# A change to a kernel

A Trainium2 kernel in raw Bass. Each change is traced through the code before it is run; then its result is given, and at the end why.

## The inputs

From the reference program:

~~~python
kernel_name = 'mk_decoder_postln_d1_seqx_r8_18f8ac'
~~~

The reference program's inputs, by name, type and shape:

~~~text
x: float32 [4, 256, 256]
ctx_1024: float32 [4, 256, 128]
L0_attn_wq: float32 [256, 256]
L0_attn_wk: float32 [256, 256]
L0_attn_wv: float32 [256, 256]
L0_attn_wo: float32 [256, 256]
L0_attn_rel_pos: float32 [127, 8]
L0_xattn_in_proj_w: float32 [256, 128]
L0_xattn_conv_w: float32 [256, 1, 4]
L0_xattn_conv_b: float32 [256]
L0_xattn_x_proj_w: float32 [40, 256]
L0_xattn_dt_proj_w: float32 [256, 8]
L0_xattn_dt_proj_b: float32 [256]
L0_xattn_A_log: float32 [256, 16]
L0_xattn_D: float32 [256]
L0_ffn_Wr: float32 [256, 4]
L0_ffn_br: float32 [4]
L0_ffn_Wg: float32 [4, 256, 1024]
L0_ffn_Wu: float32 [4, 256, 1024]
L0_ffn_Wd: float32 [4, 1024, 256]
~~~

## The kernel

This version passes the check below. Parts that the changes do not touch are left out, as marked.

~~~python
from contextlib import ExitStack
import concourse.bass as bass
from concourse import mybir
F32 = mybir.dt.float32
BF16 = mybir.dt.bfloat16
F16 = mybir.dt.float16
I32 = mybir.dt.int32
U32 = mybir.dt.uint32
ALU = mybir.AluOpType
ACT = mybir.ActivationFunctionType
AX = mybir.AxisListType
P = 128
BATCH, SEQ, DM = 4, 256, 256
TOK = BATCH * SEQ
TT = TOK // P
KT = DM // P
HEADS, DH = 32, 8
HALF = 512
DC = 128
STATES, TAPS, RANK = 16, 4, 8
PAD = TAPS - 1
PB = PAD + SEQ
TABLE = 127
ROWS = 6 * DH
QUADS = HEADS // 4
VW = DH + 1
SPREAD = 2 * SEQ - 1
QB = P // 2
EXPERTS, DFF = 4, 1024
FT = DFF // P
SLOTS = TT + EXPERTS - 1
EPS = 1e-5
POOL_UNITS = 3 * STATES
KEEP_WARM = 60
LOG1P = [0.99999994, -0.499994934, 0.333190948, -0.24842976, 0.191059828, -0.136631951, 0.0782253519,
         -0.0295048691, 0.00523260189]
RSQRT_SEED = 0x5F3759DF
FAR = 2048
def decoder_layer(nc, x, ctx_in, wq, wk, wv, wo, rel_pos, in_proj_w, conv_w, conv_b, x_proj_w, dt_proj_w,
                  dt_proj_b, A_log, D, Wr, br, Wg, Wu, Wd, out):
    with ExitStack() as stack:
        def sb(name, shape, dt=F32):
            return stack.enter_context(nc.sbuf_tensor(name, shape, dt))
        def sem(name):
            return stack.enter_context(nc.semaphore(name))
        def dram(name, shape, dt):
            return nc.dram_tensor(name, shape, dt, kind="Internal").ap()
# ... lines 48 to 67 left out
        ARENA = 41 * 1024
        arena = sb("arena", [P, ARENA])
        top = [0]
        def carve(cols, *shape, dt=F32, rows=P):
            a = arena[0:rows, top[0]:top[0] + cols]
            top[0] += cols
            assert top[0] <= ARENA, top[0]
            if dt != F32:
                a = a.bitcast(dt)
            if len(shape) == 2:
                a = a.rearrange("p (a b) -> p a b", a=shape[0])
            if len(shape) == 3:
                a = a.rearrange("p (a b c) -> p a b c", a=shape[0], b=shape[1])
            return a
# ... lines 82 to 84 left out
        prob = [carve(4 * SEQ) for _ in range(4)]
# ... lines 86 to 100 left out
        late_at = weights_at + (EXPERTS + 1) * KT * DFF
        top[0] = late_at
        dts = carve(KT * TOK, KT, TOK)
        dtu_at = top[0]
        dtu = carve(KT * TOK, KT, TOK)
        bc3 = carve(TOK, 2, TOK, dt=BF16, rows=96)
        sel = carve(STATES * P // 2, STATES, P, dt=BF16, rows=96)
        tiles_at = top[0]
        dA = [carve(HALF, KT, SEQ) for _ in range(4)]
        dBu = [carve(HALF, KT, SEQ) for _ in range(2)]
        hst = [carve(HALF, KT, SEQ) for _ in range(4)]
        bcs = [carve(2 * SEQ, 2, SEQ) for _ in range(3)]
        gate_at = weights_end - 3 * KT * SEQ
        assert top[0] <= gate_at and gate_at >= weights_end - FT * DM
        top[0] = gate_at
        sg = carve(KT * SEQ, KT, SEQ)
        gated = carve(KT * SEQ, KT, SEQ)
        x2T = carve(KT * SEQ, KT, SEQ)
        top[0] = stacks_top // 2
        w_raw = carve(4 * KT * DM, 4 * KT, DM)
        top[0] = stacks_top // 2
# ... lines 122 to 192 left out
        xrow = carve(DM)
        xcur = carve(KT * P, KT, P)
        ge = carve(DFF)
        hcur = carve(DFF)
        hT = carve(FT * P, FT, P)
        zrow = carve(DM)
        assert top[0] <= weights_at
        rows_s = sb("rows_s", [P, SLOTS, DM])
        ps = stack.enter_context(nc.psum_tensor("ps", [P, 8, HALF], F32))
        ld_ctx = sem("ld_ctx")
        ld_x = sem("ld_x")
        ld_w = sem("ld_w")
        ld_misc = sem("ld_misc")
        consts = sem("consts")
        pe_fill = sem("pe_fill")
        act_evac = sem("act_evac")
        dve_evac = sem("dve_evac")
        conv_done = sem("conv_done")
        conv_tanh = sem("conv_tanh")
        u_ready = sem("u_ready")
        split_ready = sem("split_ready")
        dbu_ready = sem("dbu_ready")
        dbu_shared = sem("dbu_shared")
        row_order = sem("row_order")
        sp_exp = sem("sp_exp")
        hc_ready = sem("hc_ready")
        a_exp = sem("a_exp")
        dt_ready = sem("dt_ready")
        scan_in = sem("scan_in")
        bc_ready = sem("bc_ready")
        bc_taken = sem("bc_taken")
        da_ready = sem("da_ready")
        scanned = sem("scanned")
        y_added = sem("y_added")
        dve_mark = sem("dve_mark")
# ... lines 228 to 243 left out
        p_ready = sem("p_ready")
# ... lines 245 to 266 left out
        ge_ready = sem("ge_ready")
        h_ready = sem("h_ready")
# ... lines 269 to 275 left out
        F_CTX, F_INW, F_DTW, F_XIN, F_XT, F_WT, F_Q, F_V, F_LOW, F_DT, F_K, F_B, F_C = \
            0, 2, 3, 4, 8, 12, 16, 20, 24, 26, 30, 34, 36
        FILLS = 38
        DVE_FILLS = [F_INW] + list(range(F_Q, F_V)) + list(range(F_K, F_B))
        N_CTX = 9 * 16
        def wait_evac(eng, j):
            if j in DVE_FILLS:
                eng.wait_ge(dve_evac, DVE_FILLS.index(j) + 1)
            else:
                eng.wait_ge(act_evac, j + 1 - sum(i < j for i in DVE_FILLS))
        A_UNITS = {slot: [] for slot in [(0, -2), (0, -1)] + [(b, qd) for b in range(BATCH) for qd in range(QUADS)]}
        for b in range(BATCH):
            for i in range(32):
                if b == 0:
                    slot = (0, (-2, -2, -1, 0, 1)[i // 8 if i < 16 else 2 + (i - 16) // 6])
                else:
                    slot = (b - 1, i // 4 if i < 16 else 4 + (i - 16) // 6)
                A_UNITS[slot].append((b, i // 2, i % 2))
        A_DONE, count = {}, 0
        for slot in A_UNITS:
            for n, (b, pair, qt) in enumerate(A_UNITS[slot]):
                A_UNITS[slot][n] = (b, pair, qt, count)
                count += 1
                A_DONE[b, pair // 8] = count
        def quarter(units, i):
            return units[len(units) * i // 4:len(units) * (i + 1) // 4]
        END_BANKS = (7, 0, 1)
        def by_pool(m):
            return m % 4 == 3 and m < POOL_UNITS
        def wait_dbu(eng, m):
            if by_pool(m):
                eng.wait_ge(dbu_shared, m // 4 + 1)
            else:
                eng.wait_ge(dbu_ready, m + 1 - sum(by_pool(i) for i in range(m)))
        QKC = [(0, 0), (1, 0), (2, 0), (0, 1), (1, 1), (0, 2)]
        SCALE = float(DH) ** -0.5
        @block.sync
        def _(sp):
            sp.dma_start(ctx_tok, ctx_in.rearrange("b (t p) d -> p (b t) d", p=P)).then_inc(ld_ctx, 16)
            sp.dma_start(inw, in_proj_w.rearrange("(k p) d -> p k d", p=P)).then_inc(ld_ctx, 16)
            sp.dma_start(xpw, x_proj_w).then_inc(ld_ctx, 16)
            sp.dma_start(dtw, dt_proj_w.rearrange("(k p) r -> p k r", p=P)).then_inc(ld_ctx, 16)
            sp.dma_start(cw, conv_w.rearrange("(k p) o t -> p k (o t)", p=P)).then_inc(ld_ctx, 16)
# ... lines 319 to 329 left out
            sp.dma_start(br_s[:, :],
                         br.rearrange("(o e) -> o e", o=1).broadcast_to([P, EXPERTS])).then_inc(ld_misc, 16)
            sp.wait_ge(diag_ready, 1)
            sp.dma_start(diag_d, diag[:, 0:SPREAD]).then_inc(diag_out, 16)
# ... lines 334 to 343 left out
            for n, dst in enumerate((qp_d, kp_d)):
                for i in range(3):
                    sp.wait_ge(part_ready[n][i], 4 if i == 0 else 1)
                    sp.dma_start(dst[i].rearrange("(m p) t -> p m t", p=P), parts[n][i]).then_inc(part_out[i], 16)
            for i in range(3):
                sp.wait_ge(part_out[i], 32)
            def load_stack(b, hh):
                for c, (qi, ki) in enumerate(QKC):
                    lo = 64 * hh + DH * c
                    for st, src, i in ((qst, qp_d, qi), (kst, kp_d, ki)):
                        sp.dma_start(st[b % 2][lo:lo + DH, :, :],
                                     src[i][hh * P:(hh + 1) * P, b * SEQ:(b + 1) * SEQ]
                                     .rearrange("(h d) t -> d h t", d=DH)).then_inc(stack_in[b % 2][hh], 16)
            def send_max(b, hh):
                sp.wait_ge(m_ready[hh], b + 1)
                sp.dma_start(qst[b % 2][64 * hh + ROWS:64 * hh + ROWS + 1, :, :], negmT[hh]).then_inc(m_in[hh], 16)
# ... lines 360 to 368 left out
            def load_gate_up(dst, src, e):
                for k in range(KT):
                    sp.dma_start(dst[:, (e * KT + k) * DFF:(e * KT + k + 1) * DFF],
                                 src[e, k * P:(k + 1) * P, :]).then_inc(w_in, 16)
            early = [(wg_s, Wg, e) for e in range(EXPERTS)] + [(wu_s, Wu, 0)]
            def load_down(e):
                sp.dma_start(wd_s[:, e * FT * DM:(e + 1) * FT * DM].rearrange("p (k f) -> p k f", k=FT),
                             Wd[e].rearrange("(k p) f -> p k f", p=P)).then_inc(w_in, 16)
            def store_x2(b):
                sp.wait_ge(x2_ready, b + 1)
                sp.dma_start(x2_d.rearrange("(t p) c -> p t c", p=P)[:, 2 * b:2 * b + 2, :],
                             xres[:, 2 * b:2 * b + 2, :]).then_inc(x2_out, 16)
            for b in range(BATCH):
                if b >= 2:
                    store_x2(b - 2)
                for hh in range(2):
# ... lines 385 to 392 left out
                    if early:
                        load_gate_up(*early.pop(0))
            sp.wait_ge(y_added, STATES * BATCH)
            for e in range(1, EXPERTS):
                load_gate_up(wu_s, Wu, e)
# ... lines 398 to 405 left out
        def _(pool):
            g = nc.gpsimd
            order = [0]
            def link(ins):
                order[0] += 1
                ins.then_inc(pool_order, 1)
                pool.wait_ge(pool_order, order[0])
            link(g.memset(identf[:, :], 0.0))
            g.affine_select(out=identf[:, :], in_=identf[:, :], compare_op=ALU.not_equal, fill=1.0, base=0,
# ... lines 415 to 431 left out
            for buf in range(2):
                if buf:
                    pool.wait_ge(pe_fill, F_Q)
                for lo in (32, 96):
                    ins = g.memset(kst[buf][lo:lo + 32, :, :], 1.0)
# ... lines 437 to 440 left out
            for k in range(KT):
                pool.wait_ge(u_ready, k + 1)
                link(g.tensor_scalar(yT[:, k, :], u[:, k, :], dcol[:, k:k + 1], None, ALU.mult))
            def routing_constants():
                pool.wait_ge(b_scores, 4 * 3 * QUADS)
                link(g.iota(thr, pattern=[[P, TT]], base=0, channel_multiplier=0,
                            allow_small_or_imprecise_dtypes=True))
                link(g.iota(tile_no, pattern=[[1, SLOTS]], base=0, channel_multiplier=0,
                            allow_small_or_imprecise_dtypes=True))
                link(g.iota(iota16, pattern=[[1, SLOTS * P]], base=0, channel_multiplier=0,
                            allow_small_or_imprecise_dtypes=True))
                link(g.iota(tokg[:, :, 0], pattern=[[P, TT]], base=-FAR, channel_multiplier=1,
                            allow_small_or_imprecise_dtypes=True))
                link(g.memset(ones32, 1.0))
                link(g.memset(ones_b, 1.0))
                link(g.memset(ltri, 1.0))
                g.affine_select(out=ltri, in_=ltri, compare_op=ALU.is_gt, fill=0.0, base=0,
                                pattern=[[1, P]], channel_multiplier=-1).then_inc(consts, 1)
            for b in range(BATCH):
                cols = slice(b * SEQ, (b + 1) * SEQ)
                if b % 2 == 0:
                    wait_evac(pool, F_C + b // 2)
                link(g.tensor_tensor(bcf[:, :, cols], bcf[:, :, cols], bc3[:, :, cols], ALU.subtract))
                link(g.tensor_copy(bc3[32:64, :, cols], bcf[32:64, :, cols]))
                link(g.tensor_copy(bc3[64:96, :, cols], bcf[64:96, :, cols]))
                link(g.tensor_tensor(bc3[64:96, :, cols], bcf[64:96, :, cols], bc3[64:96, :, cols], ALU.subtract))
                if b:
                    pool.wait_ge(dt_ready, 1)
                    link(g.tensor_tensor(dtu[:, :, cols], dts[:, :, cols], u[:, :, cols], ALU.mult))
                pool.sem_inc(split_ready, 1)
            pool.wait_ge(scan_in, 1)
            for m in range(STATES * BATCH):
                b = m // STATES
                if m == 3 * STATES + 8:
                    routing_constants()
                if by_pool(m + 1):
                    n = m + 1
                    pool.wait_ge(bc_taken, n + 1)
                    if n >= 2:
                        pool.wait_ge(scanned, n + 3)
                    cols = slice(n // STATES * SEQ, (n // STATES + 1) * SEQ)
                    g.tensor_tensor(dBu[n % 2], dtu[:, :, cols], bcs[n % 3][:, 0:1, :].broadcast_to([P, KT, SEQ]),
                                    ALU.mult).then_inc(dbu_shared, 1)
                h = hst[m % 4]
                pool.wait_ge(scanned, m + 5)
                pool.wait_ge(bc_taken, m + 1)
                g.tensor_tensor(h, h, bcs[m % 3][:, 1, :].rearrange("p (o l) -> p o l", o=1).broadcast_to([P, KT, SEQ]),
                                ALU.mult).then_inc(hc_ready, 1)
                pool.wait_ge(hc_ready, m + 1)
                y = yT[:, :, b * SEQ:(b + 1) * SEQ]
                if m:
                    pool.wait_ge(y_added, m)
                g.tensor_tensor(y, y, h, ALU.add).then_inc(y_added, 1)
            def gather(s):
                g.indirect_dma_start(out=rows_s[:, s, :], out_offset=None, in_=x2_d,
                                     in_offset=bass.IndirectOffsetOnAxis(ap=idx[:, s:s + 1], axis=0),
                                     bounds_check=TOK - 1, oob_is_err=False).then_inc(rows_in[s], 16)
            def hand_row(s):
                pool.wait_ge(rows_in[s], 16)
                if s:
                    pool.wait_ge(xt_pe, s)
                g.tensor_copy(xrow, rows_s[:, s, :]).then_inc(xrow_ready, 1)
            def scatter(s):
                pool.wait_ge(row_ready, s + 2)
                g.indirect_dma_start(out=out.rearrange("b s d -> (b s) d"),
                                     out_offset=bass.IndirectOffsetOnAxis(ap=idx[:, s:s + 1], axis=0),
                                     in_=rows_s[:, s, :], in_offset=None,
                                     bounds_check=TOK - 1, oob_is_err=False).then_inc(out_done, 16)
            pool.wait_ge(x2_out, 16 * BATCH)
            pool.wait_ge(idx_ready, 1)
            for s in range(3):
                gather(s)
# ... lines 513 to 525 left out
        def _(pe):
            mm = nc.tensor.matmul
            def begin(j):
                if j >= 8:
                    wait_evac(pe, j - 8)
                return j % 8
# ... lines 532 to 537 left out
            R = RANK + 2 * STATES
# ... lines 539 to 571 left out
            def project_x(w, f):
                for m in range(KT):
                    for hf in range(2):
                        bank = begin(f + 2 * m + hf)
                        for k in range(KT):
                            last = mm(ps[:, bank, :], wT[:, w * KT + k, m * P:(m + 1) * P],
                                      xT[:, k, hf * HALF:(hf + 1) * HALF], start=(k == 0), stop=(k == KT - 1))
                        last.then_inc(pe_fill, 1)
# ... lines 580 to 589 left out
            def project_u(f, w, rows):
                for hf in range(2):
                    bank = begin(f + hf)
                    for k in range(KT):
                        last = mm(ps[0:rows, bank, :], w[:, k, :], u[:, k, hf * HALF:(hf + 1) * HALF],
                                  start=(k == 0), stop=(k == KT - 1))
                    last.then_inc(pe_fill, 1)
# ... lines 597 to 607 left out
            pe.wait_ge(hank_ready, 1)
            def keep_warm(count, bank=7):
                for _ in range(count):
                    mm(ps[:, bank, :], flip[:, :], hank_hi[:, :, :].rearrange("p q k -> p (q k)"), start=True,
                       stop=True)
            keep_warm(KEEP_WARM)
            wait_evac(pe, FILLS - 1)
            def spread(m):
                b, n = m // STATES, m % STATES
                if m:
                    pe.wait_ge(bc_taken, m)
                if n == 0:
                    pe.wait_ge(split_ready, b + 1)
                for i in range(2):
                    last = mm(ps[:, 5, i * SEQ:(i + 1) * SEQ], sel[:, n, :],
                              bc3[:, i, b * SEQ:(b + 1) * SEQ], start=True, stop=True)
                last.then_inc(bc_ready, 1)
            pe.wait_ge(hank_ready, 1)
            def scores_a(b, pair, qt, n):
                bank = n % 2
                hh, h0 = pair // 8, 2 * pair % 16
                if n >= 2:
                    pe.wait_ge(a_max, n - 1)
                lo = 64 * hh
                for i in range(2):
                    mm(ps[:, bank, i * SEQ:(i + 1) * SEQ], qst[b % 2][lo:lo + ROWS, h0 + i, qt * P:(qt + 1) * P],
                       kst[b % 2][lo:lo + ROWS, h0 + i, :], start=(i == 0), stop=False, skip_group_check=True)
                mm(ps[:, bank, :].rearrange("p (h k) -> p h k", h=2), flip[:, :],
                   hank_hi[:, qt:qt + 1, :].broadcast_to([P, 2, SEQ]), start=False, stop=True,
                   skip_group_check=True).then_inc(a_scores, 1)
            def scores_b(b, qd, kt, pr):
                n = 4 * (QUADS * b + qd) + 2 * kt + pr
                if n >= 3:
                    pe.wait_ge(p_ready, n - 2)
                hh, h0 = qd // 4, 4 * qd % 16
                lo, hi = 64 * hh, 64 * hh + ROWS + 1
                bank = 2 + n % 3
                for i in range(2):
                    h = h0 + 2 * pr + i
                    mm(ps[:, bank, i * SEQ:(i + 1) * SEQ], kst[b % 2][lo:hi, h, kt * P:(kt + 1) * P],
                       qst[b % 2][lo:hi, h, :], start=(i == 0), stop=False, skip_group_check=True)
                view = ps[:, bank, :].rearrange("p (h q) -> p h q", h=2)
                for c in range(SEQ // QB):
                    last = mm(view[:, :, c * QB:(c + 1) * QB],
                              hank2[:, SEQ // QB - 1 - c, kt * P:(kt + 1) * P],
                              flip2[:, :].rearrange("p (o k) -> p o k", o=1).broadcast_to([P, 2, QB]),
                              start=False, stop=True, skip_group_check=True)
                last.then_inc(b_scores, 1)
            def weigh(b, qd):
                n = QUADS * b + qd
                pe.wait_ge(pv_out, n + 1)
                pe.wait_ge(p_ready, 4 * n + 4)
                for kt in range(KT):
                    for j in range(4):
                        last = mm(ps[32 * j:32 * j + VW, 6, 0:SEQ], vaug[:, 2 * b + kt, 4 * qd + j, :],
                                  prob[2 * (n % 2) + kt][:, j * SEQ:(j + 1) * SEQ],
                                  start=(kt == 0), stop=(kt == KT - 1), skip_group_check=True)
                last.then_inc(pv_done, 1)
            misc, ending = [0], [0]
            def misc_begin():
                if ending[0]:
                    ending[0] += 1
                    pe.wait_ge(tail_dve, misc[0] - (len(END_BANKS) - 1 if ending[0] > len(END_BANKS) else 0))
                elif misc[0]:
                    pe.wait_ge(tail_dve, misc[0])
                misc[0] += 1
            def bank():
                return END_BANKS[(ending[0] - 2) % len(END_BANKS)] if ending[0] else 7
            def all_out():
                pe.wait_ge(tail_dve, misc[0])
            def turn_max(b, hh):
                pe.wait_ge(a_max, A_DONE[b, hh])
                misc_begin()
                for qt in range(KT):
                    last = nc.tensor.transpose(ps[0:HEADS // 2, bank(), qt * P:(qt + 1) * P],
                                               negm[b % 2][:, qt, 16 * hh:16 * hh + 16], identf[:, :])
                last.then_inc(tail_pe, 1)
            def tail(b, step):
                qt, k = step // 4, step % 4
                if k < 2:
                    pe.wait_ge(pv_out, QUADS * (b + 1) + 1)
                else:
                    all_out()
                misc_begin()
                if k < 2:
                    for i in range(4):
                        last = nc.tensor.transpose(ps[:, bank(), i * P:(i + 1) * P],
                                                   ctxS[b % 2][:, 4 * k + i, qt * P:(qt + 1) * P], identf[:, :])
                elif k == 2:
                    for i in range(KT):
                        last = nc.tensor.transpose(ps[:, bank(), i * P:(i + 1) * P], ctx_rows(qt)[:, i * P:(i + 1) * P],
                                                   identf[:, :])
                else:
                    for i in range(KT):
                        last = mm(ps[:, bank(), 0:DM], ctx_cols(qt)[:, i * P:(i + 1) * P], woT[:, i, :], start=(i == 0),
                                  stop=(i == KT - 1))
                last.then_inc(tail_pe, 1)
            def ctx_rows(qt):
                return (prob[0] if qt and ending[0] else ctxn)[:, 0:DM]
            def ctx_cols(qt):
                return prob[0][:, DM:2 * DM] if qt and ending[0] else ctxnT
            def turn_back(b):
                pe.wait_ge(gated_ready, b + 1)
                misc_begin()
                for i in range(4):
                    lt, k = i // 2, i % 2
                    last = nc.tensor.transpose(ps[:, bank(), i * P:(i + 1) * P], gated[:, k, lt * P:(lt + 1) * P],
                                               identf[:, :])
                last.then_inc(tail_pe, 1)
            def turn_x2(b):
                pe.wait_ge(x2_ready, b + 1)
                misc_begin()
                for i in range(4):
                    k, lt = i // 2, i % 2
                    last = nc.tensor.transpose(ps[:, bank(), i * P:(i + 1) * P], xres[:, 2 * b + lt, k * P:(k + 1) * P],
                                               identf[:, :])
                last.then_inc(tail_pe, 1)
            def route(b):
                all_out()
                misc_begin()
                for lt in range(2):
                    for k in range(KT):
                        last = mm(ps[:, bank(), lt * EXPERTS:(lt + 1) * EXPERTS], x2T[:, k, lt * P:(lt + 1) * P],
                                  wr_s[:, k, :], start=(k == 0), stop=(k == KT - 1))
                last.then_inc(tail_pe, 1)
# ... lines 733 to 770 left out
            weigh(BATCH - 1, QUADS - 1)
            ending[0] = 1
            for step in (0, 1, 4, 5):
                tail(BATCH - 1, step)
            turn_x2(BATCH - 2)
            for step in (2, 6, 3, 7):
                tail(BATCH - 1, step)
            route(BATCH - 2)
            pe.wait_ge(p_ready, 4 * QUADS * BATCH)
            keep_warm(16, 4)
            turn_back(BATCH - 1)
            keep_warm(16, 4)
            turn_x2(BATCH - 1)
            route(BATCH - 1)
            keep_warm(8, 4)
            pe.wait_ge(oh_ready, 1)
            pe.wait_ge(consts, 4)
            oh_cols = ohb.rearrange("p e t -> p (e t)")
            mm(ps[:, 5, 0:EXPERTS * TT], ltri, oh_cols, start=True, stop=True)
            mm(ps[:, 6, 0:EXPERTS * TT], ones_b, oh_cols, start=True, stop=True).then_inc(count_pe, 1)
            keep_warm(20, 4)
            for t in range(TT):
                pe.wait_ge(hot_ready, t + 1)
                for s in range(SLOTS):
                    last = mm(ps[:, 7, 4 * s:4 * s + 3], onehot[t][:, s * P:(s + 1) * P], tokg[:, t, 0:3],
                              start=(t == 0 and s == 0), stop=(t == TT - 1), skip_group_check=True)
            last.then_inc(idx_pe, 1)
            def turn_x(s):
                pe.wait_ge(xrow_ready, s + 1)
                pe.wait_ge(xcur_ready, s + 1)
                for k in range(KT):
                    last = nc.tensor.transpose(ps[:, 7, k * P:(k + 1) * P], xrow[:, k * P:(k + 1) * P],
                                               identf[:, :])
                last.then_inc(xt_pe, 1)
            def gate_up(s, e):
                pe.wait_ge(xcur_ready, s + 2)
                for w, b0 in ((wg_s, 0), (wu_s, 2)):
                    for fh in range(2):
                        for k in range(KT):
                            last = mm(ps[:, b0 + fh, :], xcur[:, k, :],
                                      w[:, bass.ds((e * KT + k) * DFF + fh * HALF, HALF)], start=(k == 0),
                                      stop=(k == KT - 1))
                last.then_inc(gu_done, 1)
            def turn_h(s):
                pe.wait_ge(h_ready, s + 1)
                for f in range(FT):
                    last = nc.tensor.transpose(ps[:, 4 + f // 4, (f % 4) * P:(f % 4 + 1) * P],
                                               hcur[:, f * P:(f + 1) * P], identf[:, :])
                last.then_inc(ht_pe, 1)
            def down(s, e):
                pe.wait_ge(ht_ready, s + 1)
                pe.wait_ge(z_ready, s + 1)
                for f in range(FT):
                    last = mm(ps[:, 6, 0:DM], hT[:, f, :], wd_s[:, bass.ds((e * FT + f) * DM, DM)], start=(f == 0),
                              stop=(f == FT - 1))
                last.then_inc(y_done, 1)
            def expert_of(s):
                return pe.value_load(e_int[0:1, bass.ds(s, 1)], min_val=0, max_val=EXPERTS - 1)
            keep_warm(16, 4)
            pe.wait_ge(idx_ready, 1)
            turn_x(0)
            pe.wait_ge(w_in, 16 * 20)
            gate_up(0, expert_of(0))
            turn_x(1)
            keep_warm(8, 4)
            turn_h(0)
            with pe.Fori(1, SLOTS - 1) as s:
                gate_up(s, expert_of(s))
                turn_x(s + 1)
                down(s - 1, expert_of(s - 1))
                turn_h(s)
            gate_up(SLOTS - 1, expert_of(SLOTS - 1))
            down(SLOTS - 2, expert_of(SLOTS - 2))
            turn_h(SLOTS - 1)
            down(SLOTS - 1, expert_of(SLOTS - 1))
        @block.scalar
        def _(act):
            A = nc.scalar.activation
            def filled(j):
                act.wait_ge(pe_fill, j + 1)
                return j % 8
            act.wait_ge(ld_ctx, N_CTX)
            A(acol, alog, ACT.Exp).then_inc(a_exp, 1)
            for j in range(2):
                bank = filled(F_CTX + j)
                A(ctxT[:, j * HALF:(j + 1) * HALF], ps[:, bank, :], ACT.Copy).then_inc(act_evac, 1)
            bank = filled(F_DTW)
            A(dtwT, ps[0:RANK, bank, 0:DM], ACT.Copy).then_inc(act_evac, 1)
            act.wait_ge(consts, 2)
            for k in range(KT):
                for hf in range(2):
                    bank = filled(F_XIN + 2 * k + hf)
                    A(xin[:, k, 2 * hf:2 * hf + 2, PAD:PB], ps[:, bank, :].rearrange("p (b l) -> p b l", b=2),
                      ACT.Copy).then_inc(act_evac, 1)
            for k in range(KT):
                for hf in range(2):
                    bank = filled(F_XT + 2 * k + hf)
                    A(xT[:, k, hf * HALF:(hf + 1) * HALF], ps[:, bank, :], ACT.Copy).then_inc(act_evac, 1)
            for w in range(4):
                bank = filled(F_WT + w)
                dst = wT[:, w * KT:(w + 1) * KT, :] if w < 3 else woT[:, :, :]
                A(dst.rearrange("p k o -> p (k o)"), ps[:, bank, :], ACT.Copy).then_inc(act_evac, 1)
            def first_parts(n, f, sc):
                for m in range(KT):
                    for hf in range(2):
                        bank = filled(f + 2 * m + hf)
                        A(parts[n][0][:, m, hf * HALF:(hf + 1) * HALF], ps[:, bank, :], ACT.Copy,
                          scale=sc).then_inc(part_ready[n][0], 1)
            def second_part(n):
                act.wait_ge(dve_evac, 1 + 4 * (n + 1))
                A(parts[n][1], rest[n], ACT.Copy).then_inc(part_ready[n][1], 1)
            first_parts(0, F_Q, SCALE)
            act.wait_ge(consts, 3)
            for j in range(4):
# ... lines 885 to 888 left out
                A(vaug[:, 2 * j:2 * j + 2, :, 0:DH].rearrange("p t h d -> p (t h) d"),
                  ps[:, bank, :].rearrange("p (h d) -> p h d", d=DH), ACT.Copy).then_inc(act_evac, 1)
            for hf in range(2):
                bank = filled(F_LOW + hf)
                A(dtlow[:, hf * HALF:(hf + 1) * HALF], ps[0:RANK, bank, :], ACT.Copy).then_inc(act_evac, 1)
            second_part(0)
            for k in range(KT):
                for hf in range(2):
                    bank = filled(F_DT + 2 * k + hf)
                    cols = slice(hf * HALF, (hf + 1) * HALF)
                    A(spt[:, k, cols], ps[:, bank, :], ACT.Abs, bias=dtb[:, k:k + 1]).then_inc(act_order, 1)
                    A(dts[:, k, cols], ps[:, bank, :], ACT.Relu, bias=dtb[:, k:k + 1]).then_inc(act_evac, 1)
            for k in range(KT):
                act.wait_ge(act_order, 2 * k + 2)
# ... lines 903 to 905 left out
            for i, f in enumerate((F_B, F_C)):
                for hf in range(2):
                    bank = filled(f + hf)
                    cols = slice(hf * HALF, (hf + 1) * HALF)
                    A(bc3[:, i, cols], ps[0:96, bank, :], ACT.Copy).then_inc(act_order, 1)
                    A(bcf[:, i, cols], ps[0:96, bank, :], ACT.Copy).then_inc(act_evac, 1)
            def decay(m):
                b, n = m // STATES, m % STATES
                act.wait_ge(scanned, m + 1 if m >= 4 else 4)
                for k in range(KT):
                    A(dA[m % 4][:, k, 1:SEQ], dts[:, k, b * SEQ + 1:(b + 1) * SEQ], ACT.Exp,
                      scale=acol[:, k, n:n + 1]).then_inc(da_ready, 1)
            act.wait_ge(scan_in, 1)
            decay(0)
            decay(1)
            def take_bc(m):
                act.wait_ge(bc_ready, m + 1)
                if m >= 3:
                    act.wait_ge(hc_ready, m - 2)
                A(bcs[m % 3].rearrange("p i l -> p (i l)"), ps[:, 5, :], ACT.Copy).then_inc(bc_taken, 1)
            def copy_context(n):
                act.wait_ge(pv_done, n + 1)
                if n >= 2 * QUADS and n % QUADS == 0:
                    act.wait_ge(x1_ready, n // QUADS - 1)
                A(ctxS[n // QUADS % 2][:, n % QUADS, :], ps[:, 6, 0:SEQ], ACT.Copy).then_inc(pv_out, 1)
            def squash(b):
                act.wait_ge(x1_ready, b + 1)
                A(sg, xres[:, 2 * b:2 * b + 2, :], ACT.Tanh, scale=0.5).then_inc(sg_ready, 1)
            take_bc(0)
            for n in range(4 * QUADS * BATCH):
                slot, kt, pr = n // 4, n // 2 % 2, n % 2
                act.wait_ge(b_scores, n + 1)
                if slot >= 2:
                    act.wait_ge(pv_done, slot - 1)
                A(prob[2 * (slot % 2) + kt][:, pr * HALF:(pr + 1) * HALF], ps[:, 2 + n % 3, :],
                  ACT.Exp).then_inc(p_ready, 1)
                if n % 2 == 0 and n // 2 + 1 < STATES * BATCH:
                    take_bc(n // 2 + 1)
                if n % 2 == 1 and n // 2 + 2 < STATES * BATCH:
                    decay(n // 2 + 2)
                if n % 4 == 2 and slot:
                    copy_context(slot - 1)
                if slot // QUADS and slot % QUADS == 6 and n % 4 == 0:
                    squash(slot // QUADS - 1)
            copy_context(QUADS * BATCH - 1)
            squash(BATCH - 1)
# ... lines 952 to 955 left out
            def take_x(s):
                act.wait_ge(xt_pe, s + 1)
                act.wait_ge(gu_done, s + 1)
                A(xcur.rearrange("p k t -> p (k t)"), ps[:, 7, 0:DM], ACT.Copy).then_inc(xcur_ready, 1)
            def silu_gate(s):
                act.wait_ge(gu_done, s + 2)
                A(ge, ps[:, 0:2, :].rearrange("p b c -> p (b c)"), ACT.Silu).then_inc(ge_ready, 1)
            def put_hT(s):
                act.wait_ge(ht_pe, s + 1)
                A(hT.rearrange("p f t -> p (f t)"), ps[:, 4:6, :].rearrange("p b c -> p (b c)"),
                  ACT.Copy).then_inc(ht_ready, 1)
            act.sem_inc(xcur_ready, 1)
            act.sem_inc(gu_done, 1)
# ... lines 969 to 979 left out
        def _(dve):
            v = nc.vector
            order = [0]
            def link(ins):
                order[0] += 1
                ins.then_inc(dve_order, 1)
                dve.wait_ge(dve_order, order[0])
            R = RANK + 2 * STATES
# ... lines 988 to 1021 left out
            def leave(n, i):
                f, sc = ((F_Q, SCALE), (F_K, 1.0))[n]
                m, cols = i // 2, slice(i % 2 * HALF, (i % 2 + 1) * HALF)
                dve.wait_ge(part_ready[n][0], i + 1)
                v.scalar_tensor_tensor(out=rest[n][:, m, cols], in0=ps[:, (f + i) % 8, :], scalar=sc,
                                       in1=parts[n][0][:, m, cols], op0=ALU.mult,
                                       op1=ALU.subtract).then_inc(dve_evac, 1)
            def third_part(n):
                dve.wait_ge(part_ready[n][1], 1)
                v.tensor_tensor(parts[n][2], rest[n], parts[n][1], ALU.subtract).then_inc(part_ready[n][2], 1)
# ... lines 1032 to 1038 left out
            def maxima(b, pair, qt, n):
                dve.wait_ge(a_scores, n + 1)
                v.tensor_reduce(negm[b % 2][:, qt, 2 * pair:2 * pair + 2],
                                ps[:, n % 2, :].rearrange("p (h k) -> p h k", h=2), axis=AX.X,
                                op=ALU.max).then_inc(a_max, 1)
# ... lines 1044 to 1067 left out
            for i in range(4):
                v.memset(dA[i][:, :, 0:1], 0.0).then_inc(scanned, 1)
            wait_evac(dve, F_B)
            link(v.memset(ps[:, 6, :], 0.0))
            dve.sem_inc(pv_out, 1)
            dve.sem_inc(scan_in, 1)
            def inject(m):
                b = m // STATES
                dve.wait_ge(bc_taken, m + 1)
                if m % STATES == 0:
                    dve.wait_ge(split_ready, b + 1)
                v.tensor_tensor(dBu[m % 2], dtu[:, :, b * SEQ:(b + 1) * SEQ],
                                bcs[m % 3][:, 0:1, :].broadcast_to([P, KT, SEQ]), ALU.mult).then_inc(dbu_ready, 1)
            def scan(m):
                flat = "p k l -> p (k l)"
                wait_dbu(dve, m)
                dve.wait_ge(da_ready, 2 * m + 2)
                if m >= 4:
                    dve.wait_ge(y_added, m - 3)
                v.tensor_tensor_scan(out=hst[m % 4].rearrange(flat), data0=dA[m % 4].rearrange(flat),
                                     data1=dBu[m % 2].rearrange(flat), initial=0.0, op0=ALU.mult,
                                     op1=ALU.add).then_inc(scanned, 1)
            misc, ending = [0], [0]
            def misc_filled():
                if ending[0]:
                    ending[0] += 1
                misc[0] += 1
                dve.wait_ge(tail_pe, misc[0])
            def bank():
                return END_BANKS[(ending[0] - 2) % len(END_BANKS)] if ending[0] else 7
            def ctx_rows(qt):
                return (prob[0] if qt and ending[0] else ctxn)[:, 0:DM]
            def ctx_cols(qt):
                return prob[0][:, DM:2 * DM] if qt and ending[0] else ctxnT
            def put_max(b, hh):
                misc_filled()
                if b:
                    dve.wait_ge(m_in[hh], 16 * b)
                link(v.tensor_scalar_mul(negmT[hh], ps[0:HEADS // 2, bank(), 0:SEQ], -1.0))
                dve.sem_inc(m_ready[hh], 1)
                dve.sem_inc(tail_dve, 1)
            def tail(b, step):
                qt, k = step // 4, step % 4
                misc_filled()
                if k < 2:
                    dve.wait_ge(tail_dve, misc[0] - 1)
                    quad = ps[:, bank(), :].rearrange("p (h c) -> p h c", c=32)
                    link(v.reciprocal(rcp.rearrange("p (h o) -> p h o", o=1), quad[:, :, DH:VW]))
                    v.tensor_tensor(ctx_rows(qt)[:, k * P:(k + 1) * P].rearrange("p (h d) -> p h d", d=DH),
                                    quad[:, :, 0:DH],
                                    rcp.rearrange("p (h o) -> p h o", o=1).broadcast_to([P, 16, DH]),
                                    ALU.mult).then_inc(tail_dve, 1)
                elif k == 2:
                    v.tensor_copy(ctx_cols(qt), ps[:, bank(), 0:DM]).then_inc(tail_dve, 1)
                else:
                    t = 2 * b + qt
                    v.tensor_tensor(xres[:, t, :], xres[:, t, :], ps[:, bank(), 0:DM], ALU.add).then_inc(tail_dve, 1)
                    dve.wait_ge(tail_dve, misc[0])
                    link(v.bn_stats(stats[:, t, :], xres[:, t, :]))
                    link(v.bn_aggr(mv[:, t, :], stats[:, t, :]))
            def seed(b):
                two = slice(2 * b, 2 * b + 2)
                vb, rb = veps[:, two], rstd[:, two]
                link(v.tensor_scalar_add(vb, mv[:, two, 1], EPS))
                link(v.tensor_scalar(rb.bitcast(I32), vb.bitcast(I32), 1, None, ALU.logical_shift_right))
                link(v.tensor_scalar(rb.bitcast(I32), rb.bitcast(I32), -1.0, float(RSQRT_SEED), ALU.mult, ALU.add))
                link(v.tensor_scalar_mul(vb, vb, -0.5))
            def newton(b):
                two = slice(2 * b, 2 * b + 2)
                vb, rb, wb = veps[:, two], rstd[:, two], nwt[:, two]
                link(v.tensor_tensor(wb, rb, rb, ALU.mult))
                link(v.tensor_tensor(wb, wb, vb, ALU.mult))
                link(v.scalar_tensor_tensor(out=rb, in0=wb, scalar=1.5, in1=rb, op0=ALU.add, op1=ALU.mult))
            def centre(b, ready):
                for t in (2 * b, 2 * b + 1):
                    link(v.tensor_scalar(xres[:, t, :], xres[:, t, :], mv[:, t, 0:1], rstd[:, t:t + 1],
                                         ALU.subtract, ALU.mult))
                dve.sem_inc(ready, 1)
            def normalise(b, ready):
                seed(b)
                for _ in range(3):
                    newton(b)
                centre(b, ready)
            def gate(b):
                dve.wait_ge(sg_ready, b + 1)
                dve.wait_ge(y_added, STATES * (b + 1))
                link(v.scalar_tensor_tensor(out=sg, in0=sg, scalar=1.0, in1=xres[:, 2 * b:2 * b + 2, :], op0=ALU.add,
                                            op1=ALU.mult))
                v.scalar_tensor_tensor(out=gated, in0=sg, scalar=0.5, in1=yT[:, :, b * SEQ:(b + 1) * SEQ],
                                       op0=ALU.mult, op1=ALU.mult).then_inc(gated_ready, 1)
            def add_mixed(b):
                misc_filled()
                both = xres[:, 2 * b:2 * b + 2, :].rearrange("p t d -> p (t d)")
                link(v.tensor_tensor(both, both, ps[:, bank(), :], ALU.add))
                dve.sem_inc(tail_dve, 1)
                for t in (2 * b, 2 * b + 1):
                    link(v.bn_stats(stats[:, t, :], xres[:, t, :]))
                for t in (2 * b, 2 * b + 1):
                    link(v.bn_aggr(mv[:, t, :], stats[:, t, :]))
            def put_x2(b):
                misc_filled()
                v.tensor_copy(x2T.rearrange("p k t -> p (k t)"), ps[:, bank(), :]).then_inc(tail_dve, 1)
            def put_logits(b):
                misc_filled()
                v.tensor_tensor(lg[:, 2 * b:2 * b + 2, :],
                                ps[:, bank(), 0:2 * EXPERTS].rearrange("p (t e) -> p t e", e=EXPERTS),
                                br_s[:, :].rearrange("p (o e) -> p o e", o=1).broadcast_to([P, 2, EXPERTS]),
                                ALU.add).then_inc(tail_dve, 1)
            for unit in units:
                maxima(*unit)
            put_max(0, 0)
            for unit in A_UNITS[0, -1]:
                maxima(*unit)
            for b in range(BATCH):
                for qd in range(QUADS):
                    for i in range(4):
                        m = 2 * (QUADS * b + qd) + i // 2
                        if i % 2 == 0:
                            if not by_pool(m):
                                inject(m)
                        for unit in quarter(A_UNITS[b, qd], i):
                            maxima(*unit)
                        if i % 2 == 0:
                            scan(m)
                        if b >= 2 and (qd, i) == (1, 3):
                            put_logits(b - 2)
                        if b and 1 <= qd <= 4 and i % 2 == 1:
                            tail(b - 1, 2 * (qd - 1) + i // 2)
                        if b and (qd, i) == (7, 0):
# ... lines 1197 to 1276 left out
            def make_h(s):
                dve.wait_ge(ge_ready, s + 1)
                v.tensor_tensor(hcur, ge, ps[:, 2:4, :].rearrange("p b c -> p (b c)"), ALU.mult).then_inc(h_ready, 1)
# ... lines 1280 to 1282 left out
                def step(ins):
                    at[0] = at[0] + 1
                    ins.then_inc(row_order, 1)
                    dve.wait_ge(row_order, at[0])
# ... lines 1287 to 1307 left out
            ROW_STEPS = 13
# ... lines 1309 to 1313 left out
_INS = ["x", "ctx_1024", "L0_attn_wq", "L0_attn_wk", "L0_attn_wv", "L0_attn_wo", "L0_attn_rel_pos",
# ... lines 1315 to 1317 left out
def kernel(**inputs):
# ... lines 1319 to 1323 left out
    for name in _INS:
        a = _np.ascontiguousarray(inputs[name])
        arrays[f"in_{name}"] = a
        args.append(nc.dram_tensor(f"in_{name}", a.shape, mybir.dt.from_np(a.dtype), kind="ExternalInput").ap())
    args.append(nc.dram_tensor("out_0", (BATCH, SEQ, DM), F32, kind="ExternalOutput").ap())
# ... lines 1329 to 1332 left out
~~~

## The check

Each version is built for the chip and then run in the instruction-level simulator with its race detector on. The run must end, and the outputs must be finite and agree with the reference within bounds. A version can fail by a data race, a semaphore race, a deadlock, NaN or inf, wrong values, a read of memory that it has not written, or a refusal by the build. The simulator fills memory that was never written with NaN and refuses most reads of bytes that still belong to an earlier tile.

## Change 1, to the kernel above

~~~diff
--- before.py
+++ after.py
@@ -30,7 +30,6 @@
 FT = DFF // P
 SLOTS = TT + EXPERTS - 1
 EPS = 1e-5
-POOL_UNITS = 3 * STATES
 KEEP_WARM = 60
 LOG1P = [0.99999994, -0.499994934, 0.333190948, -0.24842976, 0.191059828, -0.136631951, 0.0782253519,
          -0.0295048691, 0.00523260189]
@@ -107,9 +106,8 @@
         sel = carve(STATES * P // 2, STATES, P, dt=BF16, rows=96)
         tiles_at = top[0]
         dA = [carve(HALF, KT, SEQ) for _ in range(4)]
-        dBu = [carve(HALF, KT, SEQ) for _ in range(2)]
         hst = [carve(HALF, KT, SEQ) for _ in range(4)]
-        bcs = [carve(2 * SEQ, 2, SEQ) for _ in range(3)]
+        cs = [carve(SEQ) for _ in range(3)]
         gate_at = weights_end - 3 * KT * SEQ
         assert top[0] <= gate_at and gate_at >= weights_end - FT * DM
         top[0] = gate_at
@@ -199,6 +197,7 @@
         assert top[0] <= weights_at
         rows_s = sb("rows_s", [P, SLOTS, DM])
         ps = stack.enter_context(nc.psum_tensor("ps", [P, 8, HALF], F32))
+        dBu = ps[:, 4, :].rearrange("p (k l) -> p k l", k=KT)
         ld_ctx = sem("ld_ctx")
         ld_x = sem("ld_x")
         ld_w = sem("ld_w")
@@ -212,7 +211,6 @@
         u_ready = sem("u_ready")
         split_ready = sem("split_ready")
         dbu_ready = sem("dbu_ready")
-        dbu_shared = sem("dbu_shared")
         row_order = sem("row_order")
         sp_exp = sem("sp_exp")
         hc_ready = sem("hc_ready")
@@ -300,13 +298,6 @@
         def quarter(units, i):
             return units[len(units) * i // 4:len(units) * (i + 1) // 4]
         END_BANKS = (7, 0, 1)
-        def by_pool(m):
-            return m % 4 == 3 and m < POOL_UNITS
-        def wait_dbu(eng, m):
-            if by_pool(m):
-                eng.wait_ge(dbu_shared, m // 4 + 1)
-            else:
-                eng.wait_ge(dbu_ready, m + 1 - sum(by_pool(i) for i in range(m)))
         QKC = [(0, 0), (1, 0), (2, 0), (0, 1), (1, 1), (0, 2)]
         SCALE = float(DH) ** -0.5
         @block.sync
@@ -473,18 +464,10 @@
                 b = m // STATES
                 if m == 3 * STATES + 8:
                     routing_constants()
-                if by_pool(m + 1):
-                    n = m + 1
-                    pool.wait_ge(bc_taken, n + 1)
-                    if n >= 2:
-                        pool.wait_ge(scanned, n + 3)
-                    cols = slice(n // STATES * SEQ, (n // STATES + 1) * SEQ)
-                    g.tensor_tensor(dBu[n % 2], dtu[:, :, cols], bcs[n % 3][:, 0:1, :].broadcast_to([P, KT, SEQ]),
-                                    ALU.mult).then_inc(dbu_shared, 1)
                 h = hst[m % 4]
                 pool.wait_ge(scanned, m + 5)
                 pool.wait_ge(bc_taken, m + 1)
-                g.tensor_tensor(h, h, bcs[m % 3][:, 1, :].rearrange("p (o l) -> p o l", o=1).broadcast_to([P, KT, SEQ]),
+                g.tensor_tensor(h, h, cs[m % 3].rearrange("p (o l) -> p o l", o=1).broadcast_to([P, KT, SEQ]),
                                 ALU.mult).then_inc(hc_ready, 1)
                 pool.wait_ge(hc_ready, m + 1)
                 y = yT[:, :, b * SEQ:(b + 1) * SEQ]
@@ -616,6 +599,7 @@
                 b, n = m // STATES, m % STATES
                 if m:
                     pe.wait_ge(bc_taken, m)
+                    pe.wait_ge(dbu_ready, m)
                 if n == 0:
                     pe.wait_ge(split_ready, b + 1)
                 for i in range(2):
@@ -637,11 +621,11 @@
                    skip_group_check=True).then_inc(a_scores, 1)
             def scores_b(b, qd, kt, pr):
                 n = 4 * (QUADS * b + qd) + 2 * kt + pr
-                if n >= 3:
-                    pe.wait_ge(p_ready, n - 2)
+                if n >= 2:
+                    pe.wait_ge(p_ready, n - 1)
                 hh, h0 = qd // 4, 4 * qd % 16
                 lo, hi = 64 * hh, 64 * hh + ROWS + 1
-                bank = 2 + n % 3
+                bank = 2 + n % 2
                 for i in range(2):
                     h = h0 + 2 * pr + i
                     mm(ps[:, bank, i * SEQ:(i + 1) * SEQ], kst[b % 2][lo:hi, h, kt * P:(kt + 1) * P],
@@ -777,18 +761,18 @@
                 tail(BATCH - 1, step)
             route(BATCH - 2)
             pe.wait_ge(p_ready, 4 * QUADS * BATCH)
-            keep_warm(16, 4)
+            keep_warm(16, 2)
             turn_back(BATCH - 1)
-            keep_warm(16, 4)
+            keep_warm(16, 2)
             turn_x2(BATCH - 1)
             route(BATCH - 1)
-            keep_warm(8, 4)
+            keep_warm(8, 2)
             pe.wait_ge(oh_ready, 1)
             pe.wait_ge(consts, 4)
             oh_cols = ohb.rearrange("p e t -> p (e t)")
             mm(ps[:, 5, 0:EXPERTS * TT], ltri, oh_cols, start=True, stop=True)
             mm(ps[:, 6, 0:EXPERTS * TT], ones_b, oh_cols, start=True, stop=True).then_inc(count_pe, 1)
-            keep_warm(20, 4)
+            keep_warm(20, 2)
             for t in range(TT):
                 pe.wait_ge(hot_ready, t + 1)
                 for s in range(SLOTS):
@@ -826,13 +810,13 @@
                 last.then_inc(y_done, 1)
             def expert_of(s):
                 return pe.value_load(e_int[0:1, bass.ds(s, 1)], min_val=0, max_val=EXPERTS - 1)
-            keep_warm(16, 4)
+            keep_warm(16, 2)
             pe.wait_ge(idx_ready, 1)
             turn_x(0)
             pe.wait_ge(w_in, 16 * 20)
             gate_up(0, expert_of(0))
             turn_x(1)
-            keep_warm(8, 4)
+            keep_warm(8, 2)
             turn_h(0)
             with pe.Fori(1, SLOTS - 1) as s:
                 gate_up(s, expert_of(s))
@@ -922,7 +906,7 @@
                 act.wait_ge(bc_ready, m + 1)
                 if m >= 3:
                     act.wait_ge(hc_ready, m - 2)
-                A(bcs[m % 3].rearrange("p i l -> p (i l)"), ps[:, 5, :], ACT.Copy).then_inc(bc_taken, 1)
+                A(cs[m % 3], ps[:, 5, SEQ:2 * SEQ], ACT.Copy).then_inc(bc_taken, 1)
             def copy_context(n):
                 act.wait_ge(pv_done, n + 1)
                 if n >= 2 * QUADS and n % QUADS == 0:
@@ -937,7 +921,7 @@
                 act.wait_ge(b_scores, n + 1)
                 if slot >= 2:
                     act.wait_ge(pv_done, slot - 1)
-                A(prob[2 * (slot % 2) + kt][:, pr * HALF:(pr + 1) * HALF], ps[:, 2 + n % 3, :],
+                A(prob[2 * (slot % 2) + kt][:, pr * HALF:(pr + 1) * HALF], ps[:, 2 + n % 2, :],
                   ACT.Exp).then_inc(p_ready, 1)
                 if n % 2 == 0 and n // 2 + 1 < STATES * BATCH:
                     take_bc(n // 2 + 1)
@@ -1076,16 +1060,18 @@
                 dve.wait_ge(bc_taken, m + 1)
                 if m % STATES == 0:
                     dve.wait_ge(split_ready, b + 1)
-                v.tensor_tensor(dBu[m % 2], dtu[:, :, b * SEQ:(b + 1) * SEQ],
-                                bcs[m % 3][:, 0:1, :].broadcast_to([P, KT, SEQ]), ALU.mult).then_inc(dbu_ready, 1)
+                dve.wait_ge(scanned, m + 4)
+                v.tensor_tensor(dBu, dtu[:, :, b * SEQ:(b + 1) * SEQ],
+                                ps[:, 5, 0:SEQ].rearrange("p (o l) -> p o l", o=1).broadcast_to([P, KT, SEQ]),
+                                ALU.mult).then_inc(dbu_ready, 1)
             def scan(m):
                 flat = "p k l -> p (k l)"
-                wait_dbu(dve, m)
+                dve.wait_ge(dbu_ready, m + 1)
                 dve.wait_ge(da_ready, 2 * m + 2)
                 if m >= 4:
                     dve.wait_ge(y_added, m - 3)
                 v.tensor_tensor_scan(out=hst[m % 4].rearrange(flat), data0=dA[m % 4].rearrange(flat),
-                                     data1=dBu[m % 2].rearrange(flat), initial=0.0, op0=ALU.mult,
+                                     data1=dBu.rearrange(flat), initial=0.0, op0=ALU.mult,
                                      op1=ALU.add).then_inc(scanned, 1)
             misc, ending = [0], [0]
             def misc_filled():
@@ -1183,8 +1169,7 @@
                     for i in range(4):
                         m = 2 * (QUADS * b + qd) + i // 2
                         if i % 2 == 0:
-                            if not by_pool(m):
-                                inject(m)
+                            inject(m)
                         for unit in quarter(A_UNITS[b, qd], i):
                             maxima(*unit)
                         if i % 2 == 0:
~~~

### Trace

1. Hunks in order.
- `POOL_UNITS`, `by_pool`, `wait_dbu` and semaphore `dbu_shared` are removed.
- SBUF: two `dBu` tiles go, and three `bcs` tiles of 2*SEQ become three `cs` tiles of SEQ.
- `dBu` becomes a view of PSUM bank 4, `[P, 2, 256]` fp32.
- Pool: its share of the injection goes, and `h*C` reads `cs[m % 3]`.
- PE: `spread(m)` also waits `dbu_ready >= m`. `scores_b` rotates over banks 2 and 3 with wait `p_ready >= n - 1`. Six late `keep_warm(.., 4)` calls move to bank 2.
- ACT: `take_bc` copies only columns 256:512 of bank 5, and the Exp reads bank `2 + n % 2`.
- DVE: `inject` waits `scanned >= m + 4`, reads bank 5 columns 0:256 and writes bank 4. `scan` reads bank 4. `inject` now runs for every m.

2. Space and names. `dBu` and `bcs` took 2*512 + 3*512 = 2560 columns, and `cs` takes 768. The arena shrinks here, and `top[0] = gate_at` resets what follows. `hst` moves down by 1024 columns. Whether a left-out carve names an address inside this region is not printed. All printed uses of `bcs` and `dbu_shared` are replaced.

3. Operand rules. `inject` has inputs `dtu` (SBUF) and bank 5 (PSUM) with an fp32 output to PSUM. The Trainium skill (PSUM page) allows a VectorE instruction one PSUM tensor input and 4-byte writes, so this is legal. `scan` reads `dA` from SBUF and `dBu` from PSUM, again one PSUM input. `dBu` is 2*256*4 = 2048 bytes, exactly one bank. Pool reads `cs`, which is SBUF, so it never touches PSUM. These close.

4. Bank 5: can PE, ACT and DVE meet in it? For m=0, `spread(0)` increments `bc_ready` to 1, and `take_bc(0)` waits 1 and makes `bc_taken` 1. `inject(0)` waits `bc_taken >= 1` and makes `dbu_ready` 1. `spread(1)` waits `bc_taken >= 1` and `dbu_ready >= 1`. For m=30, `spread(30)` waits 30 of each, so `take_bc(29)` and `inject(29)` have finished. `take_bc(30)` waits `bc_ready >= 31`, which follows that spread. At m=63, `inject(63)` waits `bc_taken >= 64`. All three engines take turns. The later count matmul into bank 5 waits `oh_ready`, whose producer is left out.

5. Bank 4: who wrote it before `inject(0)`? Fill 36 (36 % 8 = 4) was evacuated by ACT. PE runs `wait_evac(pe, FILLS - 1)` before any spread, and `inject(0)` follows `bc_taken`. During the loop `scores_b` uses 2 and 3 only. `inject(m)` overwrites bank 4 after `scanned >= m + 4`: the four memsets give 4 and scans 0..m-1 give m. `scan(m)` waits `dbu_ready >= m + 1`, all increments now coming from DVE injections in order. This closes.

6. `cs` reuse. `take_bc(m)` for m >= 3 waits `hc_ready >= m - 2`, meaning Pool's product m-3 is done, and that was the last reader of slot m % 3. Pool waits `bc_taken >= m + 1`. The B half no longer has a copy, and `inject` reads it directly. This closes.

7. `scores_b` banks. n=2 writes bank 2 and waits `p_ready >= 1`, so Exp 0 has read bank 2. n=3 waits 2, and bank 3 is free. n=127 waits 126, so Exp 125 has left bank 3. This closes for reuse.

8. Can the new waits form a cycle? After Exp n for even n, ACT stands in `take_bc(n/2 + 1)`, which needs `spread(n/2 + 1)`, which now needs `inject(n/2)`. That injection needs `bc_taken` n/2 + 1, already given two trips before, and `scan(n/2 - 1)`, whose decay was issued earlier. DVE also passes `maxima` first, needing `a_scores` from PE. The order of `spread`, `scores_a` and `scores_b` on PE lies in left-out lines 733 to 770, so this stays open. Nothing printed shows a cycle.

9. The `keep_warm` calls moved to bank 2. The first three follow `pe.wait_ge(p_ready, 4 * QUADS * BATCH)`, so `p_ready` = 128 and ACT has no more reads of banks 2 and 3. `END_BANKS` are 7, 0, 1, so the tails do not use bank 2. The `(20, 2)` and `(16, 2)` calls come before the first `gate_up`. Same-queue matmuls complete in program order. These five close.

10. The sixth: `gate_up(0, expert_of(0))`, `turn_x(1)`, `keep_warm(8, 2)`, `turn_h(0)`. `gate_up` runs `for w, b0 in ((wg_s, 0), (wu_s, 2))` with `ps[:, b0 + fh, :]`, so banks 2 and 3 now hold the up projection of slot 0. The reader is DVE's `make_h`: `v.tensor_tensor(hcur, ge, ps[:, 2:4, :]...)` after `ge_ready >= 1`. Is there anything between that read and `keep_warm`? `turn_x(1)` waits `xrow_ready >= 2` and `xcur_ready >= 2`. The first comes from Pool's row copies. The second is ACT's initial increment plus `take_x(0)`, which waits `gu_done >= 1` and `xt_pe >= 1`. Neither follows `make_h(0)`. The wait that does, `h_ready >= 1`, stands in `turn_h(0)`, after `keep_warm`.

11. So eight matmuls with `start=True` write all 512 columns of bank 2 with nothing ordering them against DVE's read. DVE needs a whole ACT Silu over 1024 elements first, so PE probably overwrites bank 2 before or during that read. With bank 4 the same call was harmless, because only `turn_h(0)` uses bank 4 next. The PSUM page says a TensorE write and a VectorE read in the same bank and quadrant at once is a collision. If the overwrite finishes first, half of `hcur` for slot 0 is built from Hankel data and the output is wrong.

12. Remaining place: `turn_h` writes banks 4 and 5 after the scans. The x2 and gating chain waits `y_added`, which needs all scans, so bank 4 is free by then.

13. Weighing. The recurrence's new PSUM accesses are ordered by `dbu_ready`, `bc_taken` and `scanned`. The certain fault is `keep_warm(8, 2)` against `make_h(0)`, an unordered write and read of bank 2 on every schedule. Wrong values would follow from the same place, but the race detector meets the conflict first. A deadlock from the left-out PE order is only possible. The forecast is a data race.

Verdict before the run: it fails with a data race (chance of passing: 4 in 100).

### Result

The version failed with a data race.

~~~text
PsumBankConflict: PSUM bank conflict (core 0): DVE READ(ps) and the earlier PE WRITE(ps) both use PSUM bank 2, partitions 0-31, and nothing orders them: the earlier instruction is PE instruction #2065 and engine DVE is only synchronized with PE instructions through #2055.
Prior Instruction I-3620 :  PE Matmult out=[dt.float32@ps_set+1024:[[4096, 128], [1, 512]]] in=[dt.float16@hank_hi_set:[[512, 128], [1, 512]], dt.float16@flip_set:[[128, 128], [1, 128]]] start_tensor_calc=True stop_tensor_calc=True tile_size=(128, 128) tile_position=(0, 0) 
Current Instruction I-6544 : DVE TensorTensor wait:S[ge_ready]>=1 out=[dt.float32@arena_set+11264:[[41984, 128], [1, 1024]]] in=[dt.float32@arena_set+10240:[[41984, 128], [1, 1024]], dt.float32@ps_set+1024:[[4096, 128], [1, 1024]]] op=AluOpType.mult  update:S[h_ready]++1
~~~

## Trying a fix

Steps 10 and 11 found it: PE #2065 fits the last of the eight matmuls of `keep_warm(8, 2)`, and DVE, synchronized through #2055, reads bank 2 in `make_h(0)` after `ge_ready` 1. The repair needs a bank without a pending reader; bank 4 is next written by `turn_h(0)`.

~~~diff
--- before.py
+++ after.py
@@ -817,5 +817,5 @@
             gate_up(0, expert_of(0))
             turn_x(1)
-            keep_warm(8, 2)
+            keep_warm(8, 4)
             turn_h(0)
             with pe.Fori(1, SLOTS - 1) as s:
~~~

The eight matmuls leave banks 2 and 3 to `make_h(0)`. Bank 4 held `dBu`, but PE has by then waited `gated_ready` >= 4 in `turn_back`, which DVE raises after its last scan. ACT reads bank 4 again only after `ht_pe`. The other five moved calls precede `gate_up(0)` and keep bank 2. The remaining risk is a later conflict or wrong value that this stop hid, for instance through a left-out carve. Chance of passing: 93 in 100.

The patched version passed the check.

The run confirms that the one line sufficed in the simulator; the patched version was not run on a chip. This cures the fault: the filler leaves bank 2 to `make_h(0)`, and no wait is added. It gives up one of the six moved fillers, and the recurrence through PSUM stays whole. The other five kept bank 2 and passed in the same run, though no run tested that hunk alone. No other printed place needs the same mend.

## Why change 1 failed

A TensorE write and a VectorE read of one PSUM bank and quadrant need an order between them. The rule comes from the message and the Trainium skill's PSUM page.

Before the change the filler wrote bank 4, whose next writer is `turn_h(0)` on the same queue.

On a chip, which does not arbitrate, an overlap raises an error, and an earlier overwrite spoils slot 0 (not run).

The trace in hindsight. The forecast was right. Step 10 decided it, because it asked of this one call who still reads bank 2 and whether a wait before the filler follows that read. Recounted, steps 2, 7 and 9 hold: 2560 against 768 columns, `p_ready` 126 at n=127, and five fillers before `gate_up(0)`. Step 8 left the PE order open because it rested on left-out lines. The patched version keeps all the new waits and passed, so it settles that doubt as no deadlock, and likewise the address doubt of step 2 and the PSUM recurrence of steps 4 and 5, for the simulator.

To carry over. When filler matmuls are moved to another PSUM bank, check each call separately for a live result in that bank: who reads it, and whether a wait on PE before the filler follows that read.
